# A change to a kernel

A Trainium2 kernel in raw Bass. Each change is traced through the code before it is run; then its result is given, and at the end why.

## The inputs

From the reference program:

~~~python
kernel_name = 'mk_gnn_ffn_d1_gnn_r64_5c7ece'
~~~

The reference program's inputs, by name, type and shape:

~~~text
x: float32 [20000, 256]
src: int32 [10000]
dst: int32 [10000]
edge_attr_3: float32 [10000, 3]
edge_attr_8: float32 [10000, 8]
L0_gnn_fc_w1: float32 [8, 64]
L0_gnn_fc_w2: float32 [64, 320]
L0_gnn_lin_w0: float32 [64, 64]
L0_gnn_lin_w1: float32 [64, 64]
L0_ffn_gate_w: float32 [256, 8]
L0_ffn_gate_b: float32 [8]
L0_ffn_w1: float32 [8, 256, 1024]
L0_ffn_b1: float32 [8, 1024]
L0_ffn_w2: float32 [8, 1024, 256]
L0_ffn_b2: float32 [8, 256]
~~~

## The kernel

This version passes the check below. Parts that the changes do not touch are left out, as marked.

~~~python
from contextlib import ExitStack
import numpy as np
import concourse.bass as bass
from concourse import mybir
ALU = mybir.AluOpType
ACT = mybir.ActivationFunctionType
AX = mybir.AxisListType
F32 = mybir.dt.float32
F32R = mybir.dt.float32r
BF16 = mybir.dt.bfloat16
I32 = mybir.dt.int32
U32 = mybir.dt.uint32
P = 128
D = 256
MUL = 64
NN, NE = 20000, 10000
GT = 4
# ... lines 18 to 21 left out
EG = -(-NE // GR)
# ... lines 23 to 47 left out
class Chain:
    def __init__(self, engine, sem, spare=None):
        self.engine, self.sem, self.base, self.n, self.spare = engine, sem, 0, 0, spare
    def apart(self):
        self.engine.sem_inc(self.spare, 1)
    def mark(self, ins):
        ins.then_inc(self.sem, 1)
        self.n += 1
        return ins
    def wait(self, back=0):
        self.engine.wait_ge(self.sem, self.base + (self.n - back))
    def link(self, ins):
        self.mark(ins)
        self.wait()
# ... lines 62 to 65 left out
class Constants:
    def __init__(self, ctx, nc, io):
        self.io = io
        self.tiles = {}
        for name, shape in (
            ("ident", [P, P]),
            ("gate_w", [P, 2, NEXP]),
            ("gate_b", [P, NEXP]),
            ("valid", [P, NT]),
            ("code", [P, NT]),
            ("falling", [P, NEXP]),
            ("thresholds", [P, ET]),
            ("before", [P, P]),
            ("iota", [P, 256]),
            ("ones_row", [P, NT]),
            ("b1", [P, NEXP, HID // P]),
        ):
            self.tiles[name] = ctx.enter_context(nc.sbuf_tensor(f"c_{name}", shape, F32))
        self.loaded = ctx.enter_context(nc.semaphore("constants_loaded"))
    def load(self, sp):
        for name, tile in self.tiles.items():
            sp.dma_start(tile[:], self.io[name]).then_inc(self.loaded, 16)
    def wait(self, engine):
        engine.wait_ge(self.loaded, 16 * len(self.tiles))
    def __getitem__(self, name):
        return self.tiles[name]
def edge_and_node_block(nc, io, x1, shared, rows_in, constants):
# ... lines 93 to 105 stand in the diff
        def ps(name, shape, dt=F32):
            return ctx.enter_context(nc.psum_tensor(name, shape, dt))
        def sem(name):
            return ctx.enter_context(nc.semaphore(name))
        src = sb("src", [P, EG * GT], I32)
        dst_col = sb("dst_col", [P, EG * GT], I32)
        dst_f = sb("dst_f", [P, EG * GT])
        dst_less_trash = sb("dst_less_trash", [P, EG * GT])
        trash = sb("trash", [P, GT])
        edge_vec = sb("edge_vec", [P, EG * GT, 3])
        edge_sq = sb("edge_sq", [P, EG * GT, 3])
        edge_len = sb("edge_len", [P, EG * GT])
        root = sb("root", [P, EG * GT])
        root_bits = sb("root_bits", [P, EG * GT], I32)
        root_t = sb("root_t", [P, EG * GT])
        root_u = sb("root_u", [P, EG * GT])
        minus_half = sb("minus_half", [P, 2 * CT])
        edge_dir = sb("edge_dir", [P, EG * GT, 3])
        upper = sb("upper", [P, GR])
        lin = sb("lin", [P, 2, P])
        fc1 = sb("fc1", [8, MUL])
        fc2 = sb("fc2", [MUL, 5 * MUL])
        xin = [shared[:, h * CT * D:(h + 1) * CT * D].rearrange("p (t d) -> p t d", d=D) for h in range(2)]
        xin += [sb(f"xin{h}", [P, CT, D]) for h in range(2, RING)]
        node_stats = [sb(f"node_stats{h}", [P, CT, 6]) for h in range(2)]
        node_mv = [sb(f"node_mv{h}", [P, 2 * CT, 2]) for h in range(2)]
        node_var = sb("node_var", [P, 2 * CT])
        own_var = sb("own_var", [P, 2 * CT])
        own_bits = sb("own_bits", [P, 2 * CT], I32)
        own_root = sb("own_root", [P, 2 * CT])
        own_t = sb("own_t", [P, 2 * CT])
        own_u = sb("own_u", [P, 2 * CT])
        dst_groups = sb("dst_groups", [EG, GR], I32)
        last_row = sb("last_row", [EG, 1], I32)
        last_chunk = sb("last_chunk", [EG, 1], I32)
        chunks_col = sb("chunks_col", [EG, 1], I32)
        chunks_needed = sb("chunks_needed", [1, EG], I32)
        node_rstd = [sb(f"node_rstd{h}", [P, 2 * CT]) for h in range(2)]
        node_scale = [sb(f"node_scale{h}", [P, 2 * CT]) for h in range(4)]
        node_bias = [sb(f"node_bias{h}", [P, 2 * CT]) for h in range(4)]
        rows = [sb(f"rows{g}", [P, GT, D]) for g in range(SLOTS)]
        def late_home(g):
            n = g - SLOTS
            return NC - RING + n // 2, n % 2
        for g in range(SLOTS, EG):
# ... lines 151 to 160 stand in the diff
        hidden = sb("hidden", [MUL, GR])
        same = [[sb(f"same{h}{t}", [P, GR - t * P]) for t in range(GT)] for h in range(2)]
        later = sb("later", [P, GT])
        pick = sb("pick", [P, GT])
        msg = [sb(f"msg{h}", [P, GT, MUL, 4]) for h in range(2)]
        tmp_a = sb("tmp_a", [P, GT, 3 * MUL])
        tmp_b = sb("tmp_b", [P, GT, 3 * MUL])
        tmp_c = sb("tmp_c", [P, GT, 3 * MUL])
        tmp_d = sb("tmp_d", [P, GT, MUL])
        tmp_e = sb("tmp_e", [P, GT, MUL])
        tmp_f = sb("tmp_f", [P, GT, MUL])
        tmp_g = sb("tmp_g", [P, GT, 3 * MUL])
        tmp_h = sb("tmp_h", [P, GT, 3 * MUL])
        agg = sb("agg", [P, 2, GR])
        upd_row = sb("upd_row", [P, EG * GT], I32)
        zero = sb("zero", [P, D])
        ps_w = ps("ps_w", [P, GT, 512])
        ps_h = ps("ps_h", [MUL, GR])
        ps_agg = ps("ps_agg", [P, 2, GR])
        ps_lin = ps_agg[:].rearrange("p b (t d) -> p (b t) d", d=D)
        ps_lin_of = ps_lin.rearrange("p t (a c u) -> p t c a u", a=2, c=2)
        edges_in = sem("edges_in")
        tables_in = sem("tables_in")
        x_in = [[sem(f"x_in{h}{a}") for a in range(2)] for h in range(RING)]
        x1_out = [[sem(f"x1_out{h}{a}") for a in range(2)] for h in range(RING)]
        dst_in = [sem(f"dst_in{h}") for h in range(2)]
        emb_in = [sem(f"emb_in{h}") for h in range(2)]
        gathered = [sem(f"gathered{g}") for g in range(EG)]
        scattered = sem("scattered")
        groups_in = sem("groups_in")
        chunks_out = sem("chunks_out")
        chunks_known = sem("chunks_known")
        chunks_ready = sem("chunks_ready")
        stored = sem("stored")
        spare_pool = sem("a_spare_pool")
        cleared = sem("a_cleared")
        dve_step = sem("dve_step")
        pool_step = sem("pool_step")
        node_mv_ready = sem("node_mv_ready")
        node_coef_ready = sem("node_coef_ready")
        act_rows_ready = sem("act_rows_ready")
        dir_ready = sem("dir_ready")
        weights_ready = sem("weights_ready")
        lin_scaled = sem("lin_scaled")
        edge_mv_ready = sem("edge_mv_ready")
        edge_rstd_ready = sem("edge_rstd_ready")
        node_rstd_ready = sem("node_rstd_ready")
        coef_ready = sem("coef_ready")
        y_first = sem("y_first")
# ... lines 210 to 215 stand in the diff
        ps_w_ready = sem("ps_w_ready")
        ps_agg_ready = sem("ps_agg_ready")
        agg_ready = sem("agg_ready")
        ps_lin_ready = sem("ps_lin_ready")
        upd_ready = sem("upd_ready")
        x_v = io["x"].rearrange("(c t p) d -> c p t d", t=CT, p=P)
        x1_v = x1[:ROWS].rearrange("(c t p) d -> c p t d", t=CT, p=P)
        trash_v = x1[ROWS:].rearrange("(t p) d -> t p d", p=P)
        dst_v = io["dst"].rearrange("(g c) -> g c", c=GR)
        block = ctx.enter_context(nc.Block())
        @block.sync
        def _(sp):
            def load_rows(c, a):
                t = slice(a * GT, (a + 1) * GT)
                sp.dma_start(xin[c % RING][:, t], x_v[c, :, t]).then_inc(x_in[c % RING][a], 16)
            def load_chunk(c):
                for a in range(2):
                    load_rows(c, a)
            def load_embedding(g):
                sp.dma_start(emb[g % 2][:], io["emb"][g]).then_inc(emb_in[g % 2], 16)
            def load_receivers(g):
                sp.dma_start(dst_row[g % 2][:], dst_v[g:g + 1].broadcast_to([P, GR])).then_inc(dst_in[g % 2], 16)
            def next_embedding(g):
                if g + 2 < EG:
                    sp.wait_ge(ps_h_ready, g + 1)
                    load_embedding(g + 2)
            def next_receivers(g):
                if g + 2 < EG:
                    sp.wait_ge(same_ready, g + 1)
                    load_receivers(g + 2)
            sp.dma_start(src[:], io["src_tiles"]).then_inc(edges_in, 16)
            sp.dma_start(edge_vec[:], io["vec_tiles"]).then_inc(edges_in, 16)
            load_chunk(0)
            sp.dma_start(dst_col[:], io["dst_tiles"]).then_inc(tables_in, 16)
            load_embedding(0)
            sp.dma_start(dst_groups[:], dst_v).then_inc(groups_in, 16)
            load_chunk(1)
            load_receivers(0)
            load_embedding(1)
            load_chunk(2)
            load_receivers(1)
            load_chunk(3)
            constants.load(sp)
# ... lines 259 to 289 stand in the diff
            sp.wait_ge(scattered, 64 * (EG + 1))
            first_rows = shared[:].rearrange("p (g t d) -> p g t d", t=GT, d=D)
            for g in range(len(rows_in)):
                sp.dma_start(first_rows[:, g], x1[GR * g:GR * (g + 1)].rearrange("(t p) d -> p t d", p=P)
                             ).then_inc(rows_in[g], 16)
        @block.gpsimd
        def _(pool):
            chain = Chain(pool, pool_step)
            def gather(g):
                if g >= SLOTS:
                    c, a = late_home(g)
                    pool.wait_ge(x1_out[c % RING][a], 16 * (c // RING + 1))
                for t in range(GT):
                    nc.gpsimd.indirect_dma_start(
                        rows[g][:, t, :], None, io["x"],
                        bass.IndirectOffsetOnAxis(src[:, GT * g + t:GT * g + t + 1].bitcast(U32), 0),
# ... lines 306 to 317 stand in the diff
            def node_scales(n):
                m = CT * len(BATCHES[n])
                pool.wait_ge(node_mv_ready, BATCHES[n][-1] + 1)
                if n:
                    pool.wait_ge(node_rstd_ready, n)
                if n >= 2:
                    pool.wait_ge(node_coef_ready, n - 1)
                chain.link(nc.gpsimd.tensor_scalar(node_var[:, :m], node_mv[n % 2][:, :m, 1], EPS, None, ALU.add))
                nc.gpsimd.tensor_tensor(node_rstd[n % 2][:, :m], node_var[:, :m], minus_half[:, :m],
                                        ALU.pow).then_inc(node_rstd_ready, 1)
            def scatter(g):
                needed = pool.value_load(chunks_needed[0:1, g:g + 1], min_val=1, max_val=NC)
                pool.wait_ge(stored, needed)
                pool.sem_inc(spare_pool, 1)
                pool.wait_ge(upd_ready, g + 1)
                pool.wait_ge(row_ready, g + 1)
                pool.wait_ge(scattered, 64 * g + 64)
                for t in range(GT):
                    nc.gpsimd.indirect_dma_start(
                        x1, bass.IndirectOffsetOnAxis(upd_row[:, GT * g + t:GT * g + t + 1].bitcast(U32), 0),
                        rows[g][:, t, :], None, bounds_check=ROWS + GR - 1, compute_op=ALU.add,
                    ).then_inc(scattered, 16)
            nc.gpsimd.memset(minus_half[:], -0.5)
            nc.gpsimd.memset(zero[:], 0.0).then_inc(cleared, 1)
            pool.wait_ge(edges_in, 32)
            gather(0)
            pool.wait_ge(cleared, 1)
            gather(1)
            node_scales(0)
            edge_scales(0)
            for t in range(GT):
                pool.dma_start(trash_v[t], zero[:]).then_inc(scattered, 16)
            node_scales(1)
            edge_scales(1)
            gather(2)
            node_scales(2)
            edge_scales(2)
# ... lines 355 to 374 stand in the diff
            def rows_by_direction(g, tiles):
                for t in tiles:
                    for i in range(3):
                        ins = nc.scalar.activation(y[g % 2][:, t, 1 + i, :], y[g % 2][:, t, 0, :], ACT.Copy,
                                                   scale=edge_dir[:, GT * g + t, i:i + 1])
                if GT - 1 in tiles:
                    ins.then_inc(y_ready, 1)
            def normalised_rows(g):
                act.wait_ge(coef_ready, g + 1)
                if g >= 2:
# ... lines 385 to 392 stand in the diff
                if g:
                    act.wait_ge(ps_w_ready, g)
                nc.scalar.activation(hidden[:], ps_h[:], ACT.Silu, scale=8 ** -0.5).then_inc(hidden_ready, 1)
            def store_rows(c, a):
                t = slice(a * GT, (a + 1) * GT)
                act.wait_ge(act_rows_ready, 2 * c + a + 1)
                act.dma_start(x1_v[c, :, t], xin[c % RING][:, t]).then_inc(x1_out[c % RING][a], 16)
            def add_own_rows(c):
                if c:
                    store_rows(c - 1, 1)
                n = BATCH[c]
                act.wait_ge(node_coef_ready, n + 1)
                h = c % RING
                first = CT * (c - BATCHES[n][0])
                for t in range(CT):
                    m = slice(first + t, first + t + 1)
                    ins = nc.scalar.activation(xin[h][:, t], xin[h][:, t], ACT.Identity,
                                               bias=node_bias[n % 4][:, m], scale=node_scale[n % 4][:, m])
                    if t % GT == GT - 1:
                        ins.then_inc(act_rows_ready, 1)
                store_rows(c, 0)
            def take_agg(g):
                act.wait_ge(ps_agg_ready, g + 1)
                if g:
                    act.wait_ge(ps_lin_ready, g)
                nc.scalar.copy(agg[:, 0], ps_agg[:, 0])
                nc.scalar.copy(agg[:, 1], ps_agg[:, 1]).then_inc(agg_ready, 1)
            def take_upd(g):
                act.wait_ge(ps_lin_ready, g + 1)
                nc.scalar.copy(rows[g][:, :, :MUL], ps_lin[:, :, :MUL])
                nc.scalar.copy(rows[g][:, :, MUL:].rearrange("p t (u i) -> p t i u", i=3),
                               ps_lin[:, :, MUL:].rearrange("p t (i u) -> p t i u", i=3)).then_inc(upd_ready, 1)
            def next_rows(g):
                normalised_rows(g)
                act.wait_ge(y_first, g + 1)
                act.wait_ge(dir_ready, 1)
            for tile, name in ((fc1, "fc1"), (fc2, "fc2"), (trash, "trash"), (lin, "lin"), (upper, "upper")):
                act.dma_start(tile[:], io[name]).then_inc(tables_in, 16)
            radial_hidden(0)
            add_own_rows(0)
            next_rows(0)
# ... lines 434 to 464 stand in the diff
            def radial_first(g):
                pe.wait_ge(emb_in[g % 2], 16 * (g // 2 + 1))
                if g:
                    pe.wait_ge(hidden_ready, g)
                nc.tensor.matmul(ps_h[:], fc1[:], emb[g % 2][:], start=True, stop=True).then_inc(ps_h_ready, 1)
# ... lines 470 to 476 stand in the diff
                ins.then_inc(ps_w_ready, 1)
            def aggregate(g):
                pe.wait_ge(msg_ready, g + 1)
                pe.wait_ge(same_ready, g + 1)
                if g:
                    pe.wait_ge(upd_ready, g)
                for c in range(2):
                    for t in range(GT):
                        ins = nc.tensor.matmul(ps_agg[:, c, t * P:], msg[g % 2][:, t].rearrange("p u j -> p (u j)")[:, c::2],
                                               same[g % 2][t][:], start=t == 0, stop=t == GT - 1)
                ins.then_inc(ps_agg_ready, 1)
            def transform(g):
                pe.wait_ge(agg_ready, g + 1)
                for t in range(GT):
                    for c in range(2):
                        ins = nc.tensor.matmul(ps_lin_of[:, t, c], agg[:, c, t * P:(t + 1) * P],
                                               lin[:, c].rearrange("p (a u) -> p a u", a=2),
                                               start=True, stop=True)
                ins.then_inc(ps_lin_ready, 1)
            pe.wait_ge(tables_in, 96)
            radial_first(0)
            pe.wait_ge(weights_ready, 1)
            radial_second(0)
# ... lines 500 to 509 left out
        def _(v):
            chain = Chain(v, dve_step)
            tt, ts = nc.vector.tensor_tensor, nc.vector.tensor_scalar
            def node_statistics(c):
                n = BATCH[c]
                first = CT * (c - BATCHES[n][0])
                if c >= 2:
                    v.wait_ge(node_mv_ready, c - 1)
                for a in range(2):
                    v.wait_ge(x_in[c % RING][a], 16 * (c // RING + 1))
                    for t in range(GT):
                        ins = nc.vector.bn_stats(node_stats[c % 2][:, a * GT + t], xin[c % RING][:, a * GT + t])
                chain.link(ins)
                if n >= 2:
                    v.wait_ge(node_coef_ready, n - 1)
                for t in range(CT):
                    ins = nc.vector.bn_aggr(node_mv[n % 2][:, first + t], node_stats[c % 2][:, t])
                ins.then_inc(node_mv_ready, 1)
            def own_node_rstd(n):
                m = CT * len(BATCHES[n])
                stt = nc.vector.scalar_tensor_tensor
                v.wait_ge(node_mv_ready, BATCHES[n][-1] + 1)
                chain.link(ts(own_var[:, :m], node_mv[n % 2][:, :m, 1], EPS, None, ALU.add))
                chain.link(ts(own_bits[:, :m], own_var[:, :m].bitcast(I32), 1, None, ALU.logical_shift_right))
                chain.link(ts(own_root[:, :m].bitcast(I32), own_bits[:, :m], -1.0, float(MAGIC), ALU.mult, ALU.add))
                for i in range(3):
                    chain.link(stt(out=own_t[:, :m], in0=own_root[:, :m], scalar=-0.5, in1=own_var[:, :m], op0=ALU.mult,
                                   op1=ALU.mult))
                    chain.link(tt(own_u[:, :m], own_t[:, :m], own_root[:, :m], ALU.mult))
                    if i < 2:
                        chain.link(stt(out=own_root[:, :m], in0=own_u[:, :m], scalar=1.5, in1=own_root[:, :m],
                                       op0=ALU.add, op1=ALU.mult))
                nc.vector.scalar_tensor_tensor(out=node_rstd[n % 2][:, :m], in0=own_u[:, :m], scalar=1.5,
                                               in1=own_root[:, :m], op0=ALU.add,
                                               op1=ALU.mult).then_inc(node_rstd_ready, 1)
            def node_coefs(n):
                m = CT * len(BATCHES[n])
                if n >= BY_POOL:
                    own_node_rstd(n)
                v.wait_ge(node_rstd_ready, n + 1)
                ts(node_scale[n % 4][:, :m], node_rstd[n % 2][:, :m], 1.0, None, ALU.add)
                nc.vector.scalar_tensor_tensor(out=node_bias[n % 4][:, :m], in0=node_mv[n % 2][:, :m, 0], scalar=-1.0,
                                               in1=node_rstd[n % 2][:, :m], op0=ALU.mult,
                                               op1=ALU.mult).then_inc(node_coef_ready, 1)
# ... lines 554 to 560 stand in the diff
                                               op1=ALU.mult).then_inc(coef_ready, 1)
            def edge_statistics(g):
                if g >= EG:
                    return
                v.wait_ge(gathered[g], 64)
                if g >= 2:
                    v.wait_ge(edge_mv_ready, g - 1)
# ... lines 568 to 577 stand in the diff
                v.wait_ge(dst_in[h], 16 * (g // 2 + 1))
                if g >= 2:
                    v.wait_ge(ps_agg_ready, g - 1)
                for t in range(GT):
                    ins = nc.vector.scalar_tensor_tensor(
                        out=same[h][t][:], in0=dst_row[h][:, t * P:],
                        scalar=dst_f[:, GT * g + t:GT * g + t + 1], in1=upper[:, :GR - t * P],
                        op0=ALU.is_equal, op1=ALU.mult, accum_out=later[:, t:t + 1])
                ins.then_inc(same_ready, 1)
                v.wait_ge(same_ready, g + 1)
                chain.link(nc.vector.scalar_tensor_tensor(
                    out=pick[:], in0=later[:], scalar=1.0, in1=dst_less_trash[:, GT * g:GT * (g + 1)],
                    op0=ALU.is_equal, op1=ALU.mult))
                tt(upd_row[:, GT * g:GT * (g + 1)], pick[:], trash[:], ALU.add).then_inc(row_ready, 1)
            def messages(g, between=None):
                h = g % 2
                v.wait_ge(y_ready, g + 1)
                v.wait_ge(ps_w_ready, g + 1)
                xs = y[h][:, :, :, :MUL]
                xv = y[h][:, :, :, MUL:].rearrange("p t j (u i) -> p t j u i", i=3)
                def vec(x):
                    return x[:].rearrange("p t (u i) -> p t u i", i=3)
                def w(n):
                    return ps_w[:, :, n * MUL:(n + 1) * MUL]
                def w3(n):
                    return w(n).unsqueeze(3).broadcast_to([P, GT, MUL, 3])
                chain.mark(tt(tmp_d[:], xv[:, :, 1, :, 0], xv[:, :, 2, :, 1], ALU.add))
                chain.mark(tt(tmp_e[:], xs[:, :, 0], w(0), ALU.mult))
                chain.mark(tt(vec(tmp_b), xv[:, :, 0], w3(2), ALU.mult))
                chain.mark(tt(vec(tmp_c), xs[:, :, 1:4].rearrange("p t j u -> p t u j"), w3(1), ALU.mult))
                chain.wait(3)
                chain.mark(tt(tmp_f[:], tmp_d[:], xv[:, :, 3, :, 2], ALU.add))
                for i in range(3):
                    a, b = (i + 1) % 3, (i + 2) % 3
                    chain.mark(tt(vec(tmp_a)[:, :, :, i], xv[:, :, b + 1, :, a], xv[:, :, a + 1, :, b],
                                  ALU.subtract))
                if between is not None:
# ... lines 615 to 644 stand in the diff
                chain.link(ts(root[:].bitcast(I32), root_bits[:], -1.0, float(MAGIC), ALU.mult, ALU.add))
                for _ in range(4):
                    chain.link(stt(out=root_t[:], in0=root[:], scalar=-0.5, in1=edge_len[:], op0=ALU.mult, op1=ALU.mult))
                    chain.link(tt(root_u[:], root_t[:], root[:], ALU.mult))
                    chain.link(stt(out=root[:], in0=root_u[:], scalar=1.5, in1=root[:], op0=ALU.add, op1=ALU.mult))
                chain.link(tt(root_t[:], edge_len[:], root[:], ALU.mult))
                chain.link(ts(root_u[:], root_t[:], 1e-9, None, ALU.add))
                chain.link(nc.vector.reciprocal(root_t[:], root_u[:]))
                tt(edge_dir[:], edge_vec[:], root_t[:].unsqueeze(2).broadcast_to([P, EG * GT, 3]),
                   ALU.mult).then_inc(dir_ready, 1)
            v.wait_ge(edges_in, 32)
            chain.link(tt(edge_sq[:], edge_vec[:], edge_vec[:], ALU.mult))
            chain.link(nc.vector.tensor_reduce(edge_len[:], edge_sq[:], AX.X, ALU.add))
            chain.link(ts(edge_vec[:], edge_vec[:], 3 ** 0.5, None, ALU.mult))
            directions()
            v.wait_ge(tables_in, 96)
            for n, f in enumerate((2 ** -0.5, 3 ** -0.5, 3 ** -0.5, 6 ** -0.5, 6 ** -0.5)):
                ins = ts(fc2[:, n * MUL:(n + 1) * MUL], fc2[:, n * MUL:(n + 1) * MUL], f / 8, None, ALU.mult)
            ins.then_inc(weights_ready, 1)
            node_statistics(0)
            edge_statistics(0)
            v.wait_ge(groups_in, 16)
            chain.link(nc.vector.tensor_reduce(last_row[:], dst_groups[:], AX.X, ALU.max))
            chain.link(ts(last_chunk[:], last_row[:], (CT * P).bit_length() - 1, None, ALU.logical_shift_right))
            ts(chunks_col[:], last_chunk[:], 1.0, float(NC), ALU.add, ALU.min).then_inc(chunks_ready, 1)
# ... lines 670 to 674 left out
            node_statistics(1)
            node_coefs(0)
            edge_coefs(0)
            edge_statistics(1)
            node_coefs(1)
            edge_coefs(1)
            node_statistics(2)
            node_statistics(3)
            edge_statistics(2)
            for g in range(EG):
                step(g)
def routing_block(nc, io, x1, shared, rows_in, idx_row, put_row, first_block, first_wide, weights, constants):
# ... lines 687 to 693 left out
    with ExitStack() as ctx:
        def sb(name, shape, dt=F32):
            return ctx.enter_context(nc.sbuf_tensor(name, shape, dt))
        def ps(name, shape, dt=F32):
            return ctx.enter_context(nc.psum_tensor(name, shape, dt))
        def sem(name):
            return ctx.enter_context(nc.semaphore(name))
# ... lines 701 to 726 left out
        before = sb("before", [P, P], BF16)
# ... lines 728 to 794 left out
        coef_ready = sem("r_coef_ready")
# ... lines 796 to 821 left out
        def _(sp):
# ... lines 823 to 830 left out
            sp.wait_ge(coef_ready, NCO)
# ... lines 832 to 838 left out
        def _(pool):
            chain = Chain(pool, step_pool)
            tt, ts = nc.gpsimd.tensor_tensor, nc.gpsimd.tensor_scalar
            def coefs(n):
# ... lines 843 to 846 left out
                chain.wait(1)
                chain.mark(tt(square[:], half_gap[:], half_gap[:], ALU.mult))
                chain.wait(1)
# ... lines 850 to 855 left out
                ts(stat[:, t, 1], centre[:], -1.0, None, ALU.mult).then_inc(coef_ready, 1)
                pool.wait_ge(coef_ready, n + 1)
# ... lines 858 to 960 left out
        def _(v):
# ... lines 962 to 996 left out
            v.wait_ge(coef_ready, NCO)
            chain.wait()
# ... lines 999 to 1005 left out
            chain.wait()
# ... lines 1007 to 1016 left out
            chain.wait(1)
# ... lines 1018 to 1020 left out
            chain.wait(1)
            chain.mark(tt(place[:], total[:].rearrange("p e t -> p t e"),
                          ps_place[:, :NEXP * NT].rearrange("p (t e) -> p t e", e=NEXP), ALU.add))
            chain.wait(1)
            chain.mark(red(tiles_sum[:], more[:], AX.X, ALU.add))
            chain.wait(1)
            chain.mark(tt(place[:], place[:], chosen[:], ALU.mult))
            chain.wait(1)
            chain.mark(ts(tiles_least[:], tiles_sum[:], float(LEAST_TILES), None, ALU.max))
            chain.wait(1)
            chain.mark(red(rank[:], place[:], AX.X, ALU.add))
            chain.wait(1)
            chain.mark(stt(out=tiles[:], in0=tiles_least[:], scalar=9.0, in1=tiles_least[:], op0=ALU.is_equal,
                           op1=ALU.add))
            chain.wait(1)
            chain.mark(nc.vector.tensor_copy(rank_i[:], rank[:]))
            chain.wait(1)
            chain.mark(ts(tiles_43[:], tiles[:], 43.0, None, ALU.mult))
            chain.wait(1)
            chain.mark(ts(high_i[:], rank_i[:], 7, None, ALU.logical_shift_right))
            chain.wait(1)
            chain.mark(ts(tiles_third[:], tiles_43[:], 7, None, ALU.logical_shift_right))
            chain.mark(ts(low_i[:], rank_i[:], 127, None, ALU.bitwise_and))
            chain.wait(1)
            chain.mark(ts(blocks[:], tiles_third[:], 1.0, None, ALU.add))
            chain.mark(ts(half_i[:], rank_i[:], 8, None, ALU.logical_shift_right))
            chain.wait(1)
# ... lines 1048 to 1051 left out
            chain.wait(1)
# ... lines 1053 to 1055 left out
            chain.wait(2)
# ... lines 1057 to 1059 left out
            chain.wait(2)
            chain.mark(tt(place[:], chosen[:], over_tokens(begin_narrow), ALU.mult))
            chain.wait(1)
# ... lines 1063 to 1065 left out
            chain.wait(1)
# ... lines 1067 to 1069 left out
            chain.wait(1)
            chain.mark(tt(skipped[:], half_i[:], own_narrow[:], ALU.min))
            chain.wait(1)
# ... lines 1073 to 1098 left out
            chain.wait()
# ... lines 1100 to 1109 left out
class Weights:
# ... lines 1111 to 1115 left out
        def sb(name, dt):
            return ctx.enter_context(nc.sbuf_tensor(name, [P, self.COLS], dt))
# ... lines 1118 to 1143 left out
    def split_low(self, engine, tensor_tensor, e, s, n, highs):
        engine.wait_ge(self.raw_in[n * self.CUT // self.W1], 16 * e + 16)
        engine.wait_ge(self.hi_ready, highs)
        engine.sem_inc(self.spare, 1)
# ... lines 1148 to 1155 left out
def expert_block(nc, io, out, idx_row, put_row, first_block, first_wide, weights, constants):
    KF = HID // P
    KJ = KF // 2
    SLOTS = 4
# ... lines 1160 to 1162 left out
    with ExitStack() as ctx:
        def sb(name, shape, dt=F32):
            return ctx.enter_context(nc.sbuf_tensor(name, shape, dt))
        def ps(name, shape, dt=F32):
            return ctx.enter_context(nc.psum_tensor(name, shape, dt))
        def sem(name):
            return ctx.enter_context(nc.semaphore(name))
# ... lines 1170 to 1190 left out
        ps_h = ps("f_ps_h", [P, SLOTS, 512])
# ... lines 1192 to 1231 left out
        def _(pool):
# ... lines 1233 to 1242 left out
            def gather(b):
                pool.wait_ge(idx_ready, b)
                pool.sem_inc(spare_pool, 1)
                gather_at(idx_now)
            def add_rows(b):
                pool.wait_ge(clean_ready, b + 3)
                pool.sem_inc(spare_pool, 1)
# ... lines 1250 to 1260 left out
            gather(1)
            blocks = last_bound(pool)
            with pool.Fori(0, blocks) as b:
                pool.wait_ge(xn_ready, b + 2)
                pool.wait_ge(prob_next_ready, b + 2)
                pool.sem_inc(spare_pool, 1)
                gather(b + 2)
# ... lines 1268 to 1272 left out
        def _(act):
            def indices(b):
                nc.scalar.copy(idx_now[:], idx_row[:, bass.ds(BT * b, BT), :]).then_inc(idx_ready, 1)
            def normalise(b):
                act.wait_ge(gathered, 32 * BT * b + 32 * BT)
                act.sem_inc(spare_act, 1)
                indices(b + 1)
                for i in range(BT):
                    ins = nc.scalar.activation(xn[:, i], xg[:, i], ACT.Identity,
                                               bias=sg[:, i, 1:2], scale=sg[:, i, 0:1])
# ... lines 1283 to 1288 left out
            def relu(e, b, f, n):
                act.wait_ge(h_ready, KF * b + (f + 1))
                act.wait_ge(h_lo_ready, KJ * b + (f // 2 + 1))
                act.sem_inc(spare_act, 1)
                nc.scalar.activation(h_hi[:, f, :n * P], ps_h[:, f % SLOTS, :n * P], ACT.Relu, bias=b1[:, e, f:f + 1])
                nc.scalar.activation(h_all[f // 2 % 2][:, f % 2, :n * P], ps_h[:, f % SLOTS, :n * P], ACT.Relu,
                                     bias=b1[:, e, f:f + 1]).then_inc(h_taken, 1)
            def scale_rows(b):
# ... lines 1297 to 1300 left out
                act.sem_inc(spare_act, 1)
                for i in range(BT):
                    ins = nc.scalar.activation(y_all[:, i], y_sum[:, i], ACT.Copy, scale=prob[:, i:i + 1])
                ins.then_inc(y_all_ready, 1)
            act.sem_inc(h_taken, SLOTS)
# ... lines 1306 to 1309 left out
            def step(e, b, n, split=None):
                for f in range(KF):
# ... lines 1312 to 1314 left out
                    if f == 3:
                        act.wait_ge(turned, b + 1)
                        act.sem_inc(spare_act, 1)
                        normalise(b + 1)
                        act.wait_ge(prob_ready, b + 2)
                        act.sem_inc(spare_act, 1)
# ... lines 1321 to 1333 left out
        def _(pe):
# ... lines 1335 to 1341 left out
            def up(b, s, f, tiles):
                pe.wait_ge(h_taken, KF * b + (f + 1))
                n = 0
                for c in range(2):
                    w = slice(c * HID + f * P, c * HID + (f + 1) * P)
                    for weights, x in ((w_hi, x_hi), (w_hi, x_lo), (w_lo, x_hi)):
                        ins = nc.tensor.matmul(ps_h[:, f % SLOTS, :tiles * P], weights[s][:, w], x[:, c, :tiles * P],
# ... lines 1349 to 1351 left out
            def down(b, s, j, tiles):
                pe.wait_ge(h_taken, KF * b + (2 * j + 2 + SLOTS))
# ... lines 1354 to 1383 left out
        def _(v):
# ... lines 1385 to 1388 left out
            def split_hidden(b, j, n):
                pair = slice(2 * j, 2 * j + 2)
                v.wait_ge(h_taken, KF * b + (2 * j + 2 + SLOTS))
                tt(h_lo[:, pair, :n * P], h_all[j % 2][:, :, :n * P], h_hi[:, pair, :n * P].bitcast(F32),
                   ALU.subtract).then_inc(h_lo_ready, 1)
            def next_prob(b):
                v.wait_ge(prob_next_ready, b + 1)
                v.wait_ge(y_all_ready, b + 1)
                v.sem_inc(spare_dve, 1)
                nc.vector.tensor_copy(prob[:], prob_next[:]).then_inc(prob_ready, 1)
            def find_infinite(b):
                v.wait_ge(y_all_ready, b + 2)
                v.wait_ge(clean_ready, b + 2)
                v.sem_inc(spare_dve, 1)
# ... lines 1403 to 1405 left out
            def add_infinities(b):
                v.wait_ge(parts_ready, 3 * b + 9)
                v.wait_ge(written, 16 * BT * b + (16 * BT + 16))
                v.sem_inc(spare_dve, 1)
                nc.vector.tensor_copy(put_now[:], put_row[:, bass.ds(BT * b + BT, BT)])
                tt(clean[:], positive[:], negative[:], ALU.add).then_inc(infinite_ready, 1)
            def keep_finite(b):
                v.wait_ge(infinite_ready, b + 2)
                v.sem_inc(spare_dve, 1)
                nc.vector.copy_predicated(clean[:], finite[:], y_all[:]).then_inc(clean_ready, 1)
            nc.vector.memset(prob[:], 0.0).then_inc(prob_ready, 1)
            v.sem_inc(y_sum_ready, 1)
            v.sem_inc(h_lo_ready, 2)
            v.sem_inc(parts_ready, 3)
            v.sem_inc(clean_ready, 1)
# ... lines 1421 to 1527 left out
~~~

## The check

Each version is built for the chip and then run in the instruction-level simulator with its race detector on. The run must end, and the outputs must be finite and agree with the reference within bounds. A version can fail by a data race, a semaphore race, a deadlock, NaN or inf, wrong values, a read of memory that it has not written, or a refusal by the build. The simulator fills memory that was never written with NaN and refuses most reads of bytes that still belong to an earlier tile. The race detector takes semaphore waits and drains, with what follows from them, as order. Queue order serves between TensorE's matmuls and transposes, except in the row-tile case below; on another engine it does not order a compute instruction's write after an earlier compute instruction's read, whatever the distance. It also counts as data races, when nothing orders them, two engines on one PSUM bank and 32-partition quadrant, reads included; two matmuls from different row tiles of one tiling mode into one bank and quadrant; and two Pool instructions in which different Q7 cores both read or both write the same 16 partitions, the cores being counted from each operand's start partition. A wait on an engine's compute instruction covers its earlier compute instructions. Most reads of SBUF or PSUM bytes last written under another tensor's name are refused, padding included.

## Change 1, to the kernel above

~~~diff
--- before.py
+++ after.py
@@ -93,13 +93,14 @@
     CT = 8
     NC = NT // CT
     RING = 6
-    STEPS = 5
+    STEPS = 10
+    AHEAD = 8
     SLOTS = 14
     BATCHES = [(0,), (1,)] + [(c, c + 1) for c in range(2, NC, 2)]
     BATCH = {c: n for n, chunks in enumerate(BATCHES) for c in chunks}
     MAGIC = 0x5F3759DF
-    BY_POOL = 8
-    assert NC == 4 * STEPS
+    BY_POOL = 7
+    assert NC == 2 * STEPS
     with ExitStack() as ctx:
         def sb(name, shape, dt=F32):
             return ctx.enter_context(nc.sbuf_tensor(name, shape, dt))
@@ -151,10 +152,10 @@
             c, a = late_home(g)
             rows.append(xin[c % RING][:, a * GT:(a + 1) * GT])
         edge_stats = [sb(f"edge_stats{h}", [P, GT, 6]) for h in range(2)]
-        edge_mv = [sb(f"edge_mv{h}", [P, GT, 2]) for h in range(4)]
+        edge_mv = [sb(f"edge_mv{h}", [P, GT, 2]) for h in range(AHEAD)]
         edge_var = sb("edge_var", [P, GT])
-        edge_rstd = [sb(f"edge_rstd{h}", [P, GT]) for h in range(4)]
-        edge_shift = [sb(f"edge_shift{h}", [P, GT]) for h in range(4)]
+        edge_rstd = [sb(f"edge_rstd{h}", [P, GT]) for h in range(AHEAD)]
+        edge_shift = [sb(f"edge_shift{h}", [P, GT]) for h in range(AHEAD)]
         y = [sb(f"y{h}", [P, GT, 4, D]) for h in range(2)]
         dst_row = [sb(f"dst_row{h}", [P, GR], I32) for h in range(2)]
         emb = [sb(f"emb{h}", [8, GR]) for h in range(2)]
@@ -210,6 +211,7 @@
         y_ready = sem("y_ready")
         same_ready = sem("same_ready")
         msg_ready = sem("msg_ready")
+        w_taken = sem("w_taken")
         row_ready = sem("row_ready")
         ps_h_ready = sem("ps_h_ready")
         hidden_ready = sem("hidden_ready")
@@ -259,31 +261,26 @@
             load_chunk(4)
             load_chunk(5)
             for c in range(NC):
-                for a in range(2):
-                    if 1 <= c and c + RING - 1 < NC:
+                if c:
+                    for a in range(2):
                         sp.wait_ge(x1_out[(c - 1) % RING][a], 16 * ((c - 1) // RING + 1))
-                        load_rows(c + RING - 1, a)
-                if 1 <= c and c + RING - 1 < NC:
+                        if c + RING - 1 < NC:
+                            load_rows(c + RING - 1, a)
                     sp.sem_inc(stored, 1)
                 if c == 2:
                     sp.wait_ge(chunks_ready, 1)
                     sp.dma_start(io["chunks"], chunks_col[:]).then_inc(chunks_out, 16)
                     sp.wait_ge(chunks_out, 16)
                     sp.dma_start(chunks_needed[:], io["chunks"].rearrange("g o -> o g")).then_inc(chunks_known, 16)
-                if c % 4 == 1:
-                    next_embedding(c // 4)
-                    if c > 4:
-                        next_receivers(c // 4 - 1)
-            for c in range(NC - RING, NC):
-                for a in range(2):
-                    sp.wait_ge(x1_out[c % RING][a], 16 * (c // RING + 1))
-                sp.sem_inc(stored, 1)
-                if c == NC - RING + 1:
-                    next_receivers(STEPS - 1)
-                if c == NC - RING + 3:
-                    next_embedding(STEPS)
-            next_receivers(STEPS)
-            for g in range(STEPS + 1, EG):
+                if c % 2:
+                    next_embedding(c // 2)
+                    if c > 2:
+                        next_receivers(c // 2 - 1)
+            for a in range(2):
+                sp.wait_ge(x1_out[(NC - 1) % RING][a], 16 * ((NC - 1) // RING + 1))
+            sp.sem_inc(stored, 1)
+            next_receivers(STEPS - 1)
+            for g in range(STEPS, EG):
                 next_embedding(g)
                 next_receivers(g)
             constants.wait(sp)
@@ -306,12 +303,12 @@
                         bounds_check=NN - 1,
                     ).then_inc(gathered[g], 16)
             def edge_scales(g):
-                h = g % 4
+                h = g % AHEAD
                 pool.wait_ge(edge_mv_ready, g + 1)
                 if g:
                     pool.wait_ge(edge_rstd_ready, g)
-                if g >= 4:
-                    pool.wait_ge(y_first, g - 3)
+                if g >= AHEAD:
+                    pool.wait_ge(y_first, g - AHEAD + 1)
                 chain.link(nc.gpsimd.tensor_scalar(edge_var[:], edge_mv[h][:, :, 1], EPS, None, ALU.add))
                 nc.gpsimd.tensor_tensor(edge_rstd[h][:], edge_var[:], minus_half[:, :GT],
                                         ALU.pow).then_inc(edge_rstd_ready, 1)
@@ -355,20 +352,21 @@
             gather(3)
             gather(4)
             for n in range(3, BY_POOL):
+                gather(2 * n - 1)
+                gather(2 * n)
                 node_scales(n)
-                for g in (2 * n - 1, 2 * n):
-                    if g < SLOTS:
-                        gather(g)
-                if n % 2:
-                    edge_scales(n // 2 + 2)
+                edge_scales(2 * n - 3)
+                if 2 * n - 2 < STEPS:
+                    edge_scales(2 * n - 2)
+            gather(2 * BY_POOL - 1)
             pool.wait_ge(chunks_known, 16)
             for g in range(EG):
                 scatter(g)
-                if STEPS <= g + 4 < EG - 1:
-                    edge_scales(g + 5)
-                if 1 <= g < 4:
-                    gather(SLOTS + 2 * g - 2)
-                    gather(SLOTS + 2 * g - 1)
+                if STEPS <= g + 7 < EG:
+                    edge_scales(g + 7)
+                if 5 <= g < 8:
+                    gather(SLOTS + 2 * (g - 5))
+                    gather(SLOTS + 2 * (g - 5) + 1)
             pool.wait_ge(scattered, 64 * (EG + 1))
         @block.scalar
         def _(act):
@@ -385,8 +383,8 @@
                     act.wait_ge(msg_ready, g - 1)
                 for t in range(GT):
                     ins = nc.scalar.activation(y[g % 2][:, t, 0, :], rows[g][:, t, :], ACT.Identity,
-                                               bias=edge_shift[g % 4][:, t:t + 1],
-                                               scale=edge_rstd[g % 4][:, t:t + 1])
+                                               bias=edge_shift[g % AHEAD][:, t:t + 1],
+                                               scale=edge_rstd[g % AHEAD][:, t:t + 1])
                 ins.then_inc(y_first, 1)
             def radial_hidden(g):
                 act.wait_ge(ps_h_ready, g + 1)
@@ -434,31 +432,30 @@
             rows_by_direction(0, (0, 1))
             add_own_rows(1)
             rows_by_direction(0, (2, 3))
-            add_own_rows(2)
             radial_hidden(1)
             next_rows(1)
             rows_by_direction(1, range(GT))
-            add_own_rows(3)
             for g in range(1, STEPS):
-                c = 4 * g
-                add_own_rows(c)
+                add_own_rows(2 * g)
+                radial_hidden(g + 1)
+                if g + 1 == STEPS:
+                    add_own_rows(2 * g + 1)
+                next_rows(g + 1)
+                rows_by_direction(g + 1, (0, 1))
                 take_agg(g - 1)
-                radial_hidden(g + 1)
-                next_rows(g + 1)
-                add_own_rows(c + 1)
-                rows_by_direction(g + 1, (0, 1))
+                if g + 1 < STEPS:
+                    add_own_rows(2 * g + 1)
+                rows_by_direction(g + 1, (2, 3))
                 take_upd(g - 1)
-                add_own_rows(c + 2)
-                rows_by_direction(g + 1, (2, 3))
-                add_own_rows(c + 3)
             store_rows(NC - 1, 1)
             for g in range(STEPS, EG + 1):
                 if g + 1 < EG:
+                    radial_hidden(g + 1)
                     next_rows(g + 1)
-                    rows_by_direction(g + 1, range(GT))
+                    rows_by_direction(g + 1, (0, 1))
                 take_agg(g - 1)
                 if g + 1 < EG:
-                    radial_hidden(g + 1)
+                    rows_by_direction(g + 1, (2, 3))
                 take_upd(g - 1)
         @block.tensor
         def _(pe):
@@ -470,7 +467,7 @@
             def radial_second(g):
                 pe.wait_ge(hidden_ready, g + 1)
                 if g:
-                    pe.wait_ge(msg_ready, g)
+                    pe.wait_ge(w_taken, g)
                 for t in range(GT):
                     ins = nc.tensor.matmul(ps_w[:, t, :5 * MUL], hidden[:, t * P:(t + 1) * P], fc2[:],
                                            start=True, stop=True)
@@ -554,7 +551,7 @@
             def edge_coefs(g):
                 if g >= EG:
                     return
-                h = g % 4
+                h = g % AHEAD
                 v.wait_ge(edge_rstd_ready, g + 1)
                 nc.vector.scalar_tensor_tensor(out=edge_shift[h][:], in0=edge_mv[h][:, :, 0], scalar=-1.0,
                                                in1=edge_rstd[h][:], op0=ALU.mult,
@@ -568,10 +565,10 @@
                 for t in range(GT):
                     ins = nc.vector.bn_stats(edge_stats[g % 2][:, t], rows[g][:, t])
                 chain.link(ins)
-                if g >= 4:
-                    v.wait_ge(coef_ready, g - 3)
+                if g >= AHEAD:
+                    v.wait_ge(coef_ready, g - AHEAD + 1)
                 for t in range(GT):
-                    ins = nc.vector.bn_aggr(edge_mv[g % 4][:, t], edge_stats[g % 2][:, t])
+                    ins = nc.vector.bn_aggr(edge_mv[g % AHEAD][:, t], edge_stats[g % 2][:, t])
                 ins.then_inc(edge_mv_ready, 1)
             def receivers(g):
                 h = g % 2
@@ -615,30 +612,36 @@
                     node_statistics(between)
                 chain.wait(3)
                 chain.mark(tt(tmp_d[:], tmp_f[:], w(3), ALU.mult))
+                chain.wait(1)
+                tt(vec(tmp_h), vec(tmp_a), w3(4), ALU.mult).then_inc(w_taken, 1)
                 chain.mark(tt(tmp_g[:], tmp_b[:], tmp_c[:], ALU.add))
-                chain.wait(2)
-                chain.mark(tt(vec(tmp_h), vec(tmp_a), w3(4), ALU.mult))
-                chain.wait(2)
+                chain.wait(1)
                 chain.mark(tt(msg[h][:, :, :, 0], tmp_e[:], tmp_d[:], ALU.add))
+                v.wait_ge(w_taken, g + 1)
                 chain.wait(1)
                 tt(msg[h][:, :, :, 1:], vec(tmp_g), vec(tmp_h), ALU.add).then_inc(msg_ready, 1)
             def step(g):
                 receivers(g)
-                if g + 1 < STEPS:
-                    node_coefs(BATCH[4 * g + 2])
-                    node_statistics(4 * g + 4)
-                    messages(g, 4 * g + 5)
-                    edge_statistics(g + 3)
-                    node_coefs(BATCH[4 * g + 4])
-                    edge_coefs(g + 2)
-                    node_statistics(4 * g + 6)
-                    node_statistics(4 * g + 7)
+                if g + 2 < STEPS:
+                    messages(g, 2 * g + 4)
+                    node_coefs(BATCH[2 * g + 2])
+                    node_statistics(2 * g + 5)
                 else:
-                    if g + 1 == STEPS:
+                    if g + 2 == STEPS:
                         node_coefs(BATCH[NC - 1])
                     messages(g)
-                    edge_statistics(g + 3)
-                    edge_coefs(g + 2)
+                for n in range(EG):
+                    if statistics_step(n) == g:
+                        edge_statistics(n)
+                for n in range(EG):
+                    if coefs_step(n) == g:
+                        edge_coefs(n)
+            def statistics_step(n):
+                return (n - 3) // 2 if n < STEPS else n - 6
+            def coefs_step(n):
+                if n < 2:
+                    return -1
+                return (n - 1) // 2 if n < STEPS else n - 2
             def directions():
                 stt = nc.vector.scalar_tensor_tensor
                 chain.link(ts(root_bits[:], edge_len[:].bitcast(I32), 1, None, ALU.logical_shift_right))
~~~

### Trace

**1. The hunks, in order.**
- Constants: STEPS 5 to 10, new AHEAD = 8, BY_POOL 8 to 7.
- `edge_mv`, `edge_rstd`, `edge_shift`: rings of 4 become 8.
- New semaphore `w_taken`.
- SP: store waits, chunk loads, `stored`, embedding and receiver loads reordered.
- Pool: edge ring guard; order of gathers, node scales and edge scales, before and between scatters.
- ACT: ring index; two chunks per step; `radial_hidden` moved before `take_agg`.
- PE: `radial_second` waits on `w_taken`.
- DVE: ring index and guards; tail of `messages`; `step` with two schedule functions.

**2. Constants and space.** The scatter loop and EG = ceil(10000/512) give EG = 20. The old assert gives NC = 20, and 2 * 10 = 20 holds. There are 11 batches, with BATCH[2k] = k+1 for k from 1. The rings grow by 4*32 + 4*16 + 4*16 = 256 bytes per partition. The size of `shared` and several tiles are left out, so no total can be formed.

**3. Are all edge groups covered once, in order?** `statistics_step`: n=3,4 at step 0; 5,6 at 1; 7,8 at 2; 9 at 3; 10 at 4; 19 at 13. Groups 0..2 map to negative steps and run in the prelude. `coefs_step`: 2 at 0; 3,4 at 1; 5,6 at 2; 7,8 at 3; 9 at 4; 10 at 8; 19 at 17. Both increase, so `edge_mv_ready` and `coef_ready` count in order.

**4. Ring of 8.** `bn_aggr` for g overwrites the slot of g-8 after `coef_ready >= g-7`. That coefficient step waited on `edge_rstd_ready`, so Pool's read is covered. Pool's rstd write waits for `y_first >= g-7`, meaning ACT finished group g-8. DVE's `edge_shift` write follows `edge_rstd_ready >= g+1` and inherits that order. For g=8 the values are 1 and 1; for g=19 they are 12 and 12. Coefs 0..11 are done by step 9, before statistics(19) at step 13.

**5. `messages` counts.** Marks: tmp_d 1, tmp_e 2, tmp_b 3, tmp_c 4, tmp_f 5, tmp_a 6..8. `chain.wait(3)` reaches 5, so tmp_f is ready and the old tmp_d has been read. Mark 9 writes tmp_d. `chain.wait(1)` reaches 8, so tmp_a is complete for tmp_h. Mark 10 is tmp_g, whose inputs 3 and 4 are done. The next `chain.wait(1)` reaches 9 and covers tmp_d. Mark 11 writes msg column 0. Then `v.wait_ge(w_taken, g + 1)` covers tmp_h and `chain.wait(1)` reaches 10 for tmp_g. With `between`, the extra link only makes the first wait stronger.

**6. Does `w_taken` release ps_w too early?** Reads of ps_w are w(0), w3(2), w3(1), w(3), w3(4). The last carries the increment, and a wait on it covers the earlier ones. PE and DVE therefore do not meet in a bank. msg itself is still guarded by `pe.wait_ge(msg_ready, g + 1)` in `aggregate`.

**7. Node side on DVE.** Step 0: statistics 4, coefs 2, statistics 5. Step 7: statistics 18, coefs 9, statistics 19. Step 8: coefs 10. Statistics(2g+4), batch g+3, waits for `node_coef_ready >= g+2`, met after step g-1. Is `node_scale[n % 4]` overwritten under ACT? Coefs(g+2) replace batch g-2. The preceding statistics waited on x_in for chunk 2g+4, loaded after x1_out of chunk 2g-2, which follows ACT's use of batch g-2. For coefs 10 the x_in of chunk 19 serves. `own_node_rstd` starts at n=7, and DVE saw Pool's seventh increment in coefs(6), so the increments are ordered.

**8. SP.** At c=1..19 the count `stored` becomes c after chunk c-1 is out, and 20 at the end. Loads 6..19 fall at c=1..14. `next_embedding` runs 0..9 at odd c, then 10 onward; `next_receivers` runs 0..8, then 9 onward. The ring slot is free through x1_out. Embedding g+1 comes at c = 2g-1, needing chunk 2g-2, whose second half is issued by `add_own_rows(2g-1)` in ACT iteration g-1. `radial_hidden(g+1)` comes later, in iteration g. Embedding 11 comes at c=19, needing chunk 18, issued by `add_own_rows(19)`.

**9. Pool before the scatters.** n=3: gathers 5,6, node 3, edges 3,4. n=6: gathers 11,12, node 6, edge 9. Then gather 13. Node scale 4 stands behind edges 3,4 (statistics at step 0) and is wanted at step 2; node scale 6 stands behind edges 7,8 (step 2) and is wanted at step 4. No cycle there.

**10. Pool between scatters.** g=3..12 give edges 10..19; g=5,6,7 give gathers 14..19. Late homes are chunks 14, 15, 16 in slots 2, 3, 4, which are not refilled, and each gather waits on x1_out. Statistics(14) at step 8 needs gather 14 after scatter(5) and edge 12, whose statistics are at step 6. Statistics(18) at step 12 needs edge 14 (statistics at step 8). These close.

**11. Can scatter(0..3) block edge 10?** `next_rows(10)` sits in ACT iteration 9, before `store_rows(NC - 1, 1)`, and needs `coef_ready >= 11`, hence edge scales 10 after scatter(3). If any of groups 0..3 needed 20 chunks, scatter would await chunk 19's second half and a cycle would close. Up to 19 needed is safe, because `add_own_rows(19)` stores chunk 18's second half first. The need is the group's highest receiver shifted right by 10, plus 1. With receivers sorted, group 3 needs about 4 or 5. A runtime per-group count is useful only for such an order, but the inputs are not printed. This is a dependence on data, left as a risk.

**12. ACT against PE.** `radial_hidden(g+1)` now precedes `take_agg(g-1)`. It needs ps_h_ready g+2 and ps_w_ready g+1. The latter needs `w_taken >= g`, from messages(g-1), whose y was finished an iteration earlier. Should PE issue `radial_first(g+1)` behind `transform(g-1)`, which awaits `take_agg(g-1)`, there would be a cycle. PE's loop is in lines 500 to 509, left out, so no failure is shown by printed lines.

**13. Weighing.** Buffer guards, counts and increments close. The riskiest new access is PE's earlier write of ps_w, closed by `pe.wait_ge(w_taken, g)` with the increment on the last reader. What remains is a hang from unsorted receivers (step 11) or from the unseen PE order (step 12). Neither follows from the printed lines, so the forecast is a pass, with deadlock as the alternative.

Verdict before the run: it passes the check (chance of passing: 68 in 100).

### Result

The version passed the check.

## Why change 1 passed

A near version failed with a data race:

~~~text
RaceCondition: Single-core race (core 0)
WRITE(edge_shift1) without proper synchronization with prior op READ(edge_shift1) which is Activation instruction #43, but this WRITE is only synchronized with Activation instructions through #41.
Prior Instruction I-1243 : ACT Activation wait:S[coef_ready]>=2 out=[dt.float32@y1_set:[[4096, 128], [1, 256]]] in=[dt.float32@rows1_set:[[1024, 128], [1, 256]], dt.float32@edge_shift1_set:[[4, 128], [1, 1]], dt.float32@edge_rstd1_set:[[4, 128], [1, 1]], 0] func=ActivationFunctionType.Identity 
[cut]
~~~

From that version to this one:

~~~diff
--- before.py
+++ after.py
@@ -357,11 +357,7 @@
                 node_scales(n)
                 edge_scales(2 * n - 3)
-                edge_scales(2 * n - 2)
-            gather(2 * BY_POOL - 1)
-            for n in range(BY_POOL, STEPS):
-                if 2 * n - 3 < STEPS:
-                    edge_scales(2 * n - 3)
                 if 2 * n - 2 < STEPS:
                     edge_scales(2 * n - 2)
+            gather(2 * BY_POOL - 1)
             pool.wait_ge(chunks_known, 16)
             for g in range(EG):
@@ -644,4 +640,6 @@
                 return (n - 3) // 2 if n < STEPS else n - 6
             def coefs_step(n):
+                if n < 2:
+                    return -1
                 return (n - 1) // 2 if n < STEPS else n - 2
             def directions():
~~~

The easiest break is an edge group whose coefficients are written twice. The prelude already calls `edge_coefs(0)` and `edge_coefs(1)`, and `step` then calls every n with `coefs_step(n) == g`. The formula `(n - 1) // 2` gives -1 for n=0 but 0 for n=1. Only `if n < 2: return -1` keeps group 1 out of step 0.

The near version lacks those two lines, so step 0 runs `edge_coefs(1)` again. Its one explicit wait, `edge_rstd_ready >= 2`, was met long before, and nothing orders the rewrite of `edge_shift1` after ACT's read in `normalised_rows(1)`. The message names this pair: the read in I-1243, released by `S[coef_ready]>=2`, is Activation #43, while the write is synchronized only through #41, likely by the `y_ready` wait of `messages(0)`.

The extra `coef_ready` increment would also put every later count one ahead (not run separately).

With the guard, coefficients go 0, 1 in the prelude, 2 at step 0, 3 and 4 at step 1, up to 19 at step 17. A slot of the eight is rewritten only after Pool's `y_first` wait.

The deciding rule, that a write needs a wait covering another engine's earlier read, is stated by the check and shown in the message.

On a chip. No chip run of this version is shown, and a pass in the simulator leaves that open.

The trace in hindsight. The forecast was right. Step 3 decided it: its `coefs_step` table starts at n=2 for step 0 and is correct, but it neither evaluates that function at groups 0 and 1 nor quotes `if n < 2:`, the guard on which "covered once" rests. Step 4's ring reasoning holds once each group is written once.

Step 12 is false in "whose y was finished an iteration earlier": `y` for g-1 is completed by `rows_by_direction` in iteration g-2, two earlier. The conclusion is unaffected.

The pass settles step 11's data doubt for the inputs used and step 12's doubt about PE order for this program. Step 11 rested on a guess that receivers are sorted, and step 12 on PE's left-out loop.

To carry over. When a hand-placed prelude is combined with a schedule function that assigns every index to a step, evaluate that function at each prelude index, since floor division can bring one back into step 0 and rewrite a buffer another engine is reading.
